# A change to a kernel

A Trainium2 kernel in raw Bass. Each change is traced through the code before it is run; then its result is given, and at the end why.

## The inputs

From the reference program:

~~~python
kernel_name = 'mk_vit_tower_d1_tok_img1024_r4_d2c3ae'
~~~

The reference program's inputs, by name, type and shape:

~~~text
x: float32 [16, 3, 96, 96]
L0_tok_W1: float32 [768, 256]
L0_tok_b1: float32 [256]
L0_tok_W2: float32 [256, 256]
L0_tok_b2: float32 [256]
L0_attn_w_norm_in: float32 [256]
L0_attn_w_norm_out: float32 [256]
L0_attn_router_w1: float32 [256, 128]
L0_attn_router_w2: float32 [128, 3]
L0_attn_router_b2: float32 [3]
L0_attn_ttt_w1: float32 [256, 64]
L0_attn_ttt_b1: float32 [64]
L0_attn_ttt_w2: float32 [64, 32]
L0_attn_ttt_b2: float32 [32]
L0_attn_lambdas: float32 [8]
L0_attn_slr_wq1: float32 [256, 32]
L0_attn_slr_wq2: float32 [256, 32]
L0_attn_slr_wk1: float32 [256, 32]
L0_attn_slr_wk2: float32 [256, 32]
L0_attn_slr_wv: float32 [256, 32]
L0_attn_slr_wo: float32 [32, 256]
L0_attn_slr_lam: float32 []
L0_attn_landmarks: float32 [64, 256]
L0_attn_mix_w: float32 [512, 256]
L0_attn_bus_compress: float32 [256, 128]
L0_attn_bus_expand: float32 [128, 256]
L0_attn_bus_publish: float32 [128, 128]
L0_ffn_W_fc: float32 [1024, 256]
L0_ffn_W_proj: float32 [256, 1024]
~~~

## The kernel

This version passes the check below. Parts that the changes do not touch are left out, as marked.

~~~python
from contextlib import ExitStack
import numpy as np
import concourse.bass as bass
from concourse import mybir
ALU = mybir.AluOpType
ACT = mybir.ActivationFunctionType
F32 = mybir.dt.float32
F32R = mybir.dt.float32r
AX = mybir.AxisListType
P = 128
D = 256
DF = D // P
B = 16
GRID = 6
S = GRID * GRID
# ... lines 16 to 18 left out
DH = 32
SLOTS = 64
BUS = 128
F = 1024
MF = F // P
# ... lines 24 to 29 left out
BETA, THRESHOLD, NUM_STEPS = 0.9, 1.0, 5
G_IMAGES = (10, 6)
G_TILES = (3, 2)
G_FIRST = (0, G_IMAGES[0])
G_TOKENS = tuple(n * S for n in G_IMAGES)
G_AT = (0, G_TOKENS[0])
NG = len(G_IMAGES)
NB = max(G_IMAGES)
NT = sum(G_TILES)
GT = max(G_TOKENS)
TILES = [(g, G_AT[g] + j * (G_TOKENS[g] // G_TILES[g]), G_TOKENS[g] // G_TILES[g])
         for g in range(NG) for j in range(G_TILES[g])]
# ... lines 42 to 48 stand in the diff
PACK_A = B2_AT + D
VEC = 3 * DF + 3 + 1
QK_AT = 0
V_AT = QK_AT + DF * P
R1_AT = V_AT + DF * DH
LW_AT = R1_AT + DF * P
R2_AT = LW_AT + DF * (SLOTS + DH)
# ... lines 56 to 59 left out
PACK_F = DF * F
PACK_P = MF * D
def group_span(g):
    return slice(G_AT[g], G_AT[g] + G_TOKENS[g])
def spike_thresholds():
    f = np.float32
    def count(y):
        mem, spikes = f(0), 0
        for _ in range(NUM_STEPS):
# ... lines 69 to 83 left out
def build(nc, v_d, pw0_d, pw1_d, a_d, b_d, c_d, f_d, p_d, out_d):
    thresholds = spike_thresholds()
    ctx = ExitStack()
    with ctx:
        def sb(name, shape, dtype=F32):
            return ctx.enter_context(nc.sbuf_tensor(name, shape, dtype))
        def sem(name):
            return ctx.enter_context(nc.semaphore(name))
# ... lines 92 to 107 left out
        wf = pw[:, 0:DF * F]
        wp = pw[:, DF * F:DF * F + MF * D]
        wf_hi, wf_lo = sb("wf_hi", [P, DF * F], F32R), sb("wf_lo", [P, DF * F], F32R)
        wp_hi, wp_lo = sb("wp_hi", [P, MF * D], F32R), sb("wp_lo", [P, MF * D], F32R)
# ... lines 112 to 190 left out
        mean = sb("mean", [P, NG, DF, NB])
        row = sb("row", [NB, NG, D])
        h1 = h1p
        stats2 = sb("stats2", [P, NT, 6])
        mv2 = sb("mv2", [P, NT, 2])
        ve2 = sb("ve2", [P, NT])
        rs2 = sb("rs2", [P, NT])
# ... lines 198 to 201 left out
        count, result = xhat, a
        bank = [ctx.enter_context(nc.psum_tensor(f"bank{i}", [P, 512], F32)) for i in range(8)]
        def ps_z(g, m):
            return bank[2 * g + m][:, 0:G_TOKENS[g]]
        XT_BANKS = [6, 0, 6, 2, 2]
        def ps_h(t):
            return bank[4 + t % 2][:, 0:D]
        def ps_xt(t, f):
            return bank[XT_BANKS[t] + f][:, 0:P]
        ps_qk = [bank[0][:, 0:n] for n in G_TOKENS]
# ... lines 212 to 218 stand in the diff
        ps_r = bank[5][:, 0:DF * B].rearrange("p (f b) -> p f b", f=DF)
        ps_hid = bank[5][:, 64:64 + B]
        ps_lg = bank[5][:, 128:128 + 3 * B].rearrange("p (j b) -> p j b", j=3)
        ps_arc = bank[4][0:B, 0:SLOTS]
        ps_arct = bank[4][0:SLOTS, 64:64 + B]
        PT = [[(0, PAIRS_OF[0][0:3]), (1, PAIRS_OF[0][3:])], [(1, PAIRS_OF[1])]]
        def ps_pt(b, n):
            return bank[b][0:PAIR, 0:n * P].rearrange("p (j q) -> p j q", j=n)
        def ps_c(g):
# ... lines 228 to 236 stand in the diff
        def ps_x(t):
            return bank[X_BANKS[t]][:, 0:D]
        def ps_m(g, f):
            return bank[5][:, f * NB:f * NB + G_IMAGES[g]]
        def ps_row(g):
            return bank[5][0:G_IMAGES[g], D:2 * D]
        def ps_yt(t):
            return bank[YT_BANKS[t]][:, 0:D].rearrange("p (f n) -> p f n", f=DF)
        def ps_f(i):
            return bank[FC_BANKS[i % len(FC_BANKS)]][:, 0:G_TOKENS[i // MF]]
        def ps_y(t):
            return bank[Y_BANKS[t]][:, 0:D]
        names = """v_in warm_ready out2_ready row_ready row_taken a_in b_in c_in f_in p_in const_zero const_ready pad_ready lam_ready mixs_ready
        rw2b_ready w1lo_ready pwhi_ready pwlo_ready wfhi_ready wflo_ready wphi_ready wplo_ready
# ... lines 251 to 253 left out
        rexp_ready rden_ready rrec_ready rhid_ready lg_ready lg_added lg_max lg_shift lg_exp lg_sum lg_gsum lg_rec gate_ready
        pfull_ready s_ready smax_ready sh_ready se_ready ssum_ready srec_ready sfac_ready neg_ready
        sp_ready probs_ready pt_ready pt_taken c_ready c_taken arc_ready arcm_ready arcb_ready
# ... lines 257 to 270 left out
        def _(sp_):
# ... lines 272 to 282 left out
            sp_.dma_start(wf[:, :], f_d).then_inc(s["f_in"], 16)
            sp_.dma_start(wp[:, :], p_d).then_inc(s["p_in"], 16)
            for t, (_, t0, n) in enumerate(TILES):
                sp_.wait_ge(s["result_ready"], t + 1)
                sp_.dma_start(out_d[t0:t0 + n, :], result[0:n, t, :]).then_inc(s["out_sem"], 16)
            sp_.wait_ge(s["out_sem"], 16 * NT)
        @block.gpsimd
        def _(pool):
# ... lines 291 to 325 left out
            g_.memset(probs[:, :, :], 0.0).then_inc(s["pad_ready"], 1)
            g_.memset(comb[0:SLOTS, :], 0.0).then_inc(s["pad_ready"], 1)
            for g in range(NG):
                at = Q_AT[g] + G_TOKENS[g]
                g_.memset(qs[:, at:at + HALF - S], 0.0).then_inc(s["pad_ready"], 1)
# ... lines 331 to 339 left out
            def add_residual(t):
                n = TILES[t][2]
                pool.wait_ge(s["out2_ready"], t + 1)
                g_.tensor_tensor(h1p[0:n, t, :], out2[0:n, t, :], h0[0:n, t, :], ALU.add).then_inc(s["h1p_ready"], 1)
# ... lines 344 to 352 left out
            def wf_low(c):
                low_part(wf, wf_hi, wf_lo, c, s["wfhi_ready"], s["wflo_ready"])
            def wp_low(c):
                low_part(wp, wp_hi, wp_lo, c, s["wphi_ready"], s["wplo_ready"])
            def hid_low(i):
                g, m = divmod(i, MF)
                pool.wait_ge(s["square_ready"], i + 1)
                pool.wait_ge(s["hidhi_ready"], i + 1)
                g_.tensor_tensor(hid_lo[:, m, group_span(g)], square[:, i % NBUF, 0:G_TOKENS[g]],
                                 hid_hi[:, m, group_span(g)].bitcast(F32),
                                 ALU.subtract).then_inc(s["hidlo_pool"], 1)
            for t in TILES_OF[0]:
                ln_power(t)
            pool.wait_ge(s["v_in"], 16)
            for f in range(DF):
                g_.tensor_copy(lam_scan[:, f, :], lam[:, f:f + 1].to_broadcast([P, GT])).then_inc(s["lam_ready"], 1)
            pool.wait_ge(s["lam_ready"], DF)
            for f in range(DF):
                g_.memset(lam_scan[:, f, :].rearrange("p (b s) -> p b s", s=S)[:, :, 0:1],
                          0.0).then_inc(s["lam_ready"], 1)
            g_.tensor_scalar(one_minus_lam[:, :], lam, -1.0, 1.0, ALU.mult, ALU.add).then_inc(s["lam_ready"], 1)
            for t in TILES_OF[1]:
# ... lines 375 to 377 left out
                g_.tensor_copy(rw2_b[:, j, :], rw2[:, j:j + 1].to_broadcast([P, P])).then_inc(s["rw2b_ready"], 1)
            pool.wait_ge(s["c_in"], 16)
            pool.wait_ge(s["lam_ready"], 2 * DF + 1)
# ... lines 381 to 407 stand in the diff
        def _(act):
            e = nc.scalar
            act.dma_start(vec[:, :], v_d).then_inc(s["v_in"], 16)
# ... lines 411 to 416 left out
            n1 = K1 * G_TOKENS[1]
# ... lines 418 to 426 left out
            def normed(t):
                n = TILES[t][2]
# ... lines 429 to 431 left out
            def layernorm(t):
                n = TILES[t][2]
                e.activation(a[0:n, t, :], h0[0:n, t, :], ACT.Identity, bias=nm[0:n, t, 0:1],
                             scale=rs[0:n, t, 0:1]).then_inc(s["a_ready"], 1)
# ... lines 436 to 440 left out
            def take_q(g):
                act.wait_ge(s["qk_ready"], g + 1)
                e.activation(qs[:, Q_AT[g]:Q_AT[g] + G_TOKENS[g]], ps_qk[g][0:2 * DH, :], ACT.Copy,
                             scale=float(DH) ** -0.5).then_inc(s["q_taken"], 1)
            def take_v(g):
                act.wait_ge(s["v_ready"], g + 1)
                j0, n = PAIRS_OF[g][0], len(PAIRS_OF[g])
                e.activation(vs[:, j0:j0 + n, :].rearrange("p j d -> p (j d)"), ps_v[g],
                             ACT.Copy).then_inc(s["v_taken"], 1)
            def router_hidden():
                act.wait_ge(s["r_ready"], 1)
                e.activation(rexp[:, :], ps_hid, ACT.Exp, scale=-1.0 / S).then_inc(s["rexp_ready"], 1)
            def exps(g):
                j0, n = PAIRS_OF[g][0], len(PAIRS_OF[g])
                act.wait_ge(s["sh_ready"], g + 1)
                e.activation(se[:, :, j0:j0 + n, :], sh[:, :, j0:j0 + n, :], ACT.Exp).then_inc(s["se_ready"], 1)
            def exp_router():
                act.wait_ge(s["lg_shift"], 1)
                e.activation(lge[:, :, :], lgd[:, :, :], ACT.Exp).then_inc(s["lg_exp"], 1)
            def exp_arc():
                act.wait_ge(s["arcb_ready"], 1)
                e.activation(arc_e[:, :], ps_arc, ACT.Exp, bias=arc_b[:, :],
                             scale=float(D) ** -0.5, accum_out=arc_s[:, :]).then_inc(s["arce_ready"], 1)
            def take_probs(n_, g, part):
                act.wait_ge(s["pt_ready"], n_ + 1)
                b_, js = PT[g][part]
                e.activation(probs_t[:, js[0]:js[0] + len(js), :].rearrange("k j (i q) -> k j i q", i=2),
                             ps_pt(b_, len(js)).rearrange("k j (i q) -> k j i q", i=2)[:, :, :, 0:S],
                             ACT.Copy).then_inc(s["pt_taken"], 1)
            def squares(t):
                n = TILES[t][2]
                act.wait_ge(s["o_ready"], [1, 1, 2, 3, 3][t])
                if t >= 1:
                    act.wait_ge(s["ssq_ready"], t)
                e.activation(sqj[0:n, :], ps_o(t)[0:n, :], ACT.Square, scale=float(D) ** -0.5,
                             accum_out=ssq[0:n, t:t + 1]).then_inc(s["ssq_ready"], 1)
            def take_row(g):
                nb = G_IMAGES[g]
                act.wait_ge(s["row_ready"], g + 1)
                e.activation(row[0:nb, g, :], ps_row(g), ACT.Copy).then_inc(s["row_taken"], 1)
            def take_h1(t):
                n = TILES[t][2]
                act.wait_ge(s["x_ready"], t + 1)
                e.activation(h1[0:n, t, :], ps_x(t)[0:n, :], ACT.Copy).then_inc(s["h1_ready"], 1)
            def f_high(t):
                _, t0, n = TILES[t]
                act.wait_ge(s["yt_ready"], t + 1)
                e.activation(f_hi[:, :, t0:t0 + n], ps_yt(t)[:, :, 0:n], ACT.Copy).then_inc(s["fhi_ready"], 1)
            def high_part(w, hi, c, ready):
                at = slice(c * WC, (c + 1) * WC)
                e.activation(hi[:, at], w[:, at], ACT.Copy).then_inc(ready, 1)
            def relu_of(i):
                g = i // MF
                act.wait_ge(s["fc_ready"], i + 1)
                if i >= NBUF:
                    act.wait_ge(s["square_ready"], i - NBUF + 1)
                e.activation(relu[:, i % NBUF, 0:G_TOKENS[g]], ps_f(i), ACT.Relu).then_inc(s["relu_ready"], 1)
            def hid_high(i):
                g, m = divmod(i, MF)
                act.wait_ge(s["relu_ready"], i + 1)
                e.activation(hid_hi[:, m, group_span(g)], relu[:, i % NBUF, 0:G_TOKENS[g]],
                             ACT.Square).then_inc(s["hidhi_ready"], 1)
# ... lines 503 to 508 left out
            for t in TILES_OF[0]:
# ... lines 510 to 517 left out
            exps(0)
            act.wait_ge(s["lw_ready"], 1)
            e.activation(lmwo_mix[:, :], ps_lw, ACT.Copy).then_inc(s["lw_taken"], 1)
# ... lines 521 to 567 stand in the diff
            def mm_split(out, left, right, start, stop):
                mm(out, left[0], right[1], start=start, stop=False)
                mm(out, left[1], right[0], start=False, stop=False)
                return mm(out, left[0], right[0], start=False, stop=stop)
            def keep_warm(b_, n):
                for _ in range(n):
                    mm(bank[b_][:, :], warm[:, 0:P], warm[:, :], start=True, stop=True)
            def tokenizer_up(g, ks):
                for k in ks:
# ... lines 577 to 580 left out
                    elif k % K1 == 0:
# ... lines 582 to 602 left out
            def transpose_x(t):
                n = TILES[t][2]
                pe.wait_ge(s["xhat_ready"], t + 1)
                before = [None, None, 1, None, 4][t]
                if before:
                    pe.wait_ge(s["xt_act"], before)
                    pe.wait_ge(s["xt_dve"], before)
                transposes(lambda f: ps_xt(t, f), xhat[:, t, :], n).then_inc(s["xt_ready"], 1)
            def queries_keys(g):
                pe.wait_ge(s["xt_act"], TILES_OF[g][-1] + 1)
                pe.wait_ge(s["xt_dve"], TILES_OF[g][-1] + 1)
# ... lines 614 to 620 left out
            def values(g):
                if g >= 1:
                    pe.wait_ge(s["v_taken"], g)
                for jj, j in enumerate(PAIRS_OF[g]):
                    for k in range(DF):
                        last = mm(ps_v[g][:, jj * DH:(jj + 1) * DH], xT[:, k, j * PAIR:(j + 1) * PAIR],
                                  wv[:, k, :], start=(k == 0), stop=(k == DF - 1))
                last.then_inc(s["v_ready"], 1)
            def scores(g):
                pe.wait_ge(s["q_taken"], g + 1)
# ... lines 631 to 636 stand in the diff
                        row = HALF * (b % 2)
                        last = mm(ps_s(g, i)[row:row + HALF, (b - G_FIRST[g]) // 2, :],
                                  qs[i * DH:(i + 1) * DH, q0 + b * S:q0 + b * S + HALF],
                                  ks[i * DH:(i + 1) * DH, b * S:(b + 1) * S], start=True, stop=True)
                    last.then_inc(s["s_ready"], 1)
            def router_up():
                pe.wait_ge(s["route_ready"], 1)
                for k in range(DF):
                    last = mm(ps_hid, rw1[:, k, :], route[:, k, :], start=(k == 0), stop=(k == DF - 1))
                last.then_inc(s["r_ready"], 1)
            def router_logits():
                pe.wait_ge(s["rhid_ready"], 1)
                pe.wait_ge(s["rw2b_ready"], 3)
                for j in range(3):
                    last = mm(ps_lg[:, j, :], rw2_b[:, j, :], rhid[:, :], start=True, stop=True)
                last.then_inc(s["lg_ready"], 1)
            def arc_logits():
                for k in range(DF):
                    last = mm(ps_arc, xT[:, k, S - 1:T:S], lmwo[:, k, 0:SLOTS],
                              start=(k == 0), stop=(k == DF - 1))
                last.then_inc(s["arc_ready"], 1)
            def arc_transpose():
                pe.wait_ge(s["arcp_ready"], 1)
                nc.tensor.transpose(ps_arct, arc_p[:, :], ident[0:B, 0:B]).then_inc(s["arct_ready"], 1)
            def transpose_probs(g):
                pe.wait_ge(s["probs_ready"], 2 * (g + 1))
                if g == 0:
                    pe.wait_ge(s["q_taken"], NG)
                    pe.wait_ge(s["k_taken"], NG)
                    pe.wait_ge(s["v_taken"], NG)
                else:
                    pe.wait_ge(s["pt_taken"], len(PT[0]))
# ... lines 669 to 672 left out
            def context(g):
                pe.wait_ge(s["v_taken"], g + 1)
                pe.wait_ge(s["pt_taken"], len(PT[0]) if g == 0 else len(PT[0]) + len(PT[1]))
                for jj, j in enumerate(PAIRS_OF[g]):
                    last = mm(ps_c(g)[:, jj * PAIR:(jj + 1) * PAIR], vs[:, j, :], probs_t[:, j, :],
                              start=True, stop=True)
                last.then_inc(s["c_ready"], 1)
            def mixer(g, part, tiles=None):
# ... lines 681 to 690 left out
            def mixer_end(g):
                pe.wait_ge(s["c_taken"], g + 1)
                pe.wait_ge(s["arc_taken"], 1)
                for t in TILES_OF[g]:
                    _, t0, n = TILES[t]
                    last = mm(ps_o(t)[0:n, :], comb[:, t0:t0 + n], lmwo_mix[:, :],
                              start=False, stop=True, skip_group_check=True)
                    if t + 1 == NT or O_AT[t + 1][0] != O_AT[t][0]:
                        last.then_inc(s["o_ready"], 1)
            def image_means(g, tiles=None):
# ... lines 701 to 708 left out
                if t == TILES_OF[g][-1]:
                    last.then_inc(s["m_ready"], 1)
            def bus_rows(g):
                pe.wait_ge(s["mean_ready"], g + 1)
                for k in range(DF):
                    last = mm(ps_row(g), mean[:, g, k, 0:G_IMAGES[g]], bus_w[:, k, :],
                              start=(k == 0), stop=(k == DF - 1))
                last.then_inc(s["row_ready"], 1)
            def residual(t):
                n = TILES[t][2]
                pe.wait_ge(s["h1p_ready"], max(t + 1, 2))
                mm(ps_x(t)[0:n, :], ident[0:n, 0:n], h1p[0:n, t, :], start=True, stop=False)
            def bus_spread(g):
                nb = G_IMAGES[g]
                pe.wait_ge(s["row_taken"], g + 1)
                for t in TILES_OF[g]:
                    _, t0, n = TILES[t]
                    at = t0 - G_AT[g]
                    mm(ps_x(t)[0:n, :], image_row[0:nb, at:at + n], row[0:nb, g, :],
                       start=(g > 0), stop=True).then_inc(s["x_ready"], 1)
# ... lines 729 to 735 stand in the diff
            def mlp_up(i):
                g, m = divmod(i, MF)
                if m == 0:
                    pe.wait_ge(s["fhi_ready"], TILES_OF[g][-1] + 1)
                    pe.wait_ge(s["flo_ready"], TILES_OF[g][-1] + 1)
                if i >= len(FC_BANKS):
                    pe.wait_ge(s["relu_ready"], i - len(FC_BANKS) + 1)
                for k in range(DF):
                    at = slice(k * F + m * P, k * F + (m + 1) * P)
                    last = mm_split(ps_f(i), (wf_hi[:, at], wf_lo[:, at]),
                                    (f_hi[:, k, group_span(g)], f_lo[:, k, group_span(g)]),
                                    start=(k == 0), stop=(k == DF - 1))
# ... lines 748 to 753 stand in the diff
                        if i % 3 == 2:
                            pe.wait_ge(s["hidlo_dve"], (i + 1) // 3)
                        else:
                            pe.wait_ge(s["hidlo_pool"], by_pool(i + 1))
                    if m * D % WC == 0 and t == 0:
                        pe.wait_ge(s["wplo_ready"], m * D // WC + 1)
                    at = slice(m * D, (m + 1) * D)
                    last = mm_split(ps_y(t)[0:n, :], (hid_hi[:, m, t0:t0 + n], hid_lo[:, m, t0:t0 + n]),
                                    (wp_hi[:, at], wp_lo[:, at]), start=(m == 0), stop=(m == MF - 1))
                last.then_inc(s["y_ready"], 1)
            pe.wait_ge(s["warm_ready"], 1)
            keep_warm(7, WARM)
# ... lines 766 to 768 left out
            for t in TILES_OF[0]:
# ... lines 770 to 779 left out
            values(0)
            transpose_x(3)
            pe.wait_ge(s["pad_ready"], 2 + NG)
            scores(0)
            transpose_x(4)
            pe.wait_ge(s["h0_ready"], NT)
            pe.wait_ge(s["c_in"], 16)
            for k in range(DF):
                last = mm(ps_lw, lmwo[:, k, :], mix[:, k, :], start=(k == 0), stop=(k == DF - 1))
# ... lines 789 to 850 stand in the diff
            for k in range(KP):
                dve.wait_ge(s["pwhi_ready"], k + 1)
# ... lines 853 to 855 left out
            n1 = K1 * G_TOKENS[1]
# ... lines 857 to 861 left out
            def h0_add(t):
                n = TILES[t][2]
                dve.wait_ge(s["h_ready"], t + 1)
                v.tensor_tensor(h0[0:n, t, :], ps_h(t)[0:n, :], b2[0:n, :], ALU.add).then_inc(s["h0_ready"], 1)
            def h0_stats(t):
                n = TILES[t][2]
# ... lines 868 to 873 left out
            def h0_var(t):
                n = TILES[t][2]
                dve.wait_ge(s["mv_ready"], t + 1)
                v.scalar_tensor_tensor(ve[0:n, t, :], var_scale[0:n, :], mv[0:n, t, 1:2], var_shift[0:n, :],
                                       ALU.mult, ALU.add).then_inc(s["ve_ready"], 1)
            def neg_mean(t):
                n = TILES[t][2]
                dve.wait_ge(s["rs_ready"], t + 1)
                v.tensor_scalar(nm[0:n, t, :], rs[0:n, t, :], mv[0:n, t, 0:1], -1.0,
                                ALU.mult, ALU.mult).then_inc(s["nm_ready"], 1)
            def take_xt(t):
                _, t0, n = TILES[t]
                dve.wait_ge(s["xt_ready"], t + 1)
                v.tensor_scalar(xT[:, 1, t0:t0 + n], ps_xt(t, 1)[:, 0:n], w_in[:, 1:2], None,
                                ALU.mult).then_inc(s["xt_dve"], 1)
            def take_k(g):
                dve.wait_ge(s["qk_ready"], g + 1)
                v.tensor_copy(ks[:, group_span(g)], ps_qk[g][2 * DH:4 * DH, :]).then_inc(s["k_taken"], 1)
            def route_of():
                for f in range(DF):
                    last = v.tensor_reduce(route[:, f, :], xT[:, f, :].rearrange("p (b s) -> p b s", s=S),
                                           AX.X, ALU.add)
                last.then_inc(s["route_ready"], 1)
            def shift_scores(g):
                j0, n = PAIRS_OF[g][0], len(PAIRS_OF[g])
                for i in range(2):
                    dve.wait_ge(s["s_ready"], 2 * g + i + 1)
                    v.tensor_reduce(smax[:, i, j0:j0 + n], ps_s(g, i), AX.X, ALU.max).then_inc(s["smax_ready"], 1)
                for i in range(2):
                    dve.wait_ge(s["smax_ready"], 2 * g + i + 1)
                    last = v.tensor_tensor(sh[:, i, j0:j0 + n, :], ps_s(g, i),
                                           smax[:, i, j0:j0 + n].unsqueeze(2).to_broadcast([P, n, S]),
                                           ALU.subtract)
                last.then_inc(s["sh_ready"], 1)
# ... lines 908 to 914 stand in the diff
                dve.wait_ge(s["ssum_ready"], g + 1)
                v.reciprocal(srec[:, :, j0:j0 + n], ssum[:, :, j0:j0 + n]).then_inc(s["srec_ready"], 1)
# ... lines 917 to 922 stand in the diff
                dve.wait_ge(s["sfac_ready"], g + 1)
                v.tensor_tensor(sp[:, 1, j0:j0 + n, :], se[:, 1, j0:j0 + n, :],
                                sfac[:, j0:j0 + n].unsqueeze(2).to_broadcast([P, n, S]),
                                ALU.mult).then_inc(s["sp_ready"], 1)
                dve.wait_ge(s["sp_ready"], 2 * (g + 1))
                for r in range(2):
                    rows = slice(r * HALF, (r + 1) * HALF)
                    v.tensor_tensor(probs[rows, j0:j0 + n, r * S:(r + 1) * S], sp[rows, 0, j0:j0 + n, :],
                                    sp[rows, 1, j0:j0 + n, :], ALU.add).then_inc(s["probs_ready"], 1)
            def router_hidden():
                dve.wait_ge(s["rexp_ready"], 1)
                v.tensor_scalar(rden[:, :], rexp[:, :], 1.0, None, ALU.add).then_inc(s["rden_ready"], 1)
                dve.wait_ge(s["rden_ready"], 1)
                v.reciprocal(rrec[:, :], rden[:, :]).then_inc(s["rrec_ready"], 1)
                dve.wait_ge(s["rrec_ready"], 1)
                v.scalar_tensor_tensor(rhid[:, :], ps_hid, 1.0 / S, rrec[:, :],
                                       ALU.mult, ALU.mult).then_inc(s["rhid_ready"], 1)
            def router_shift():
                dve.wait_ge(s["lg_ready"], 1)
                v.tensor_tensor(lg[:, :, :], ps_lg.rearrange("p j b -> p b j"),
                                rb2.unsqueeze(1).to_broadcast([P, B, 3]), ALU.add).then_inc(s["lg_added"], 1)
                dve.wait_ge(s["lg_added"], 1)
                v.tensor_reduce(lgm[:, :], lg[:, :, :], AX.X, ALU.max).then_inc(s["lg_max"], 1)
                dve.wait_ge(s["lg_max"], 1)
                v.tensor_tensor(lgd[:, :, :], lg[:, :, :], lgm[:, :].unsqueeze(2).to_broadcast([P, B, 3]),
                                ALU.subtract).then_inc(s["lg_shift"], 1)
            def router_gates():
                dve.wait_ge(s["lg_exp"], 1)
                v.tensor_reduce(lgs[:, :], lge[:, :, :], AX.X, ALU.add).then_inc(s["lg_sum"], 1)
                v.tensor_tensor(gsum[:, :], lge[:, :, 1], lge[:, :, 2], ALU.add).then_inc(s["lg_gsum"], 1)
# ... lines 953 to 956 left out
                v.tensor_tensor(gate[:, :], gsum[:, :], lgr[:, :], ALU.mult).then_inc(s["gate_ready"], 1)
                v.tensor_tensor(p_full[:, :], lge[:, :, 2], lgr[:, :], ALU.mult).then_inc(s["pfull_ready"], 1)
            def arc_shift():
                dve.wait_ge(s["arc_ready"], 1)
                v.tensor_reduce(arc_m[:, :], ps_arc, AX.X, ALU.max).then_inc(s["arcm_ready"], 1)
                dve.wait_ge(s["arcm_ready"], 1)
                v.tensor_scalar(arc_b[:, :], arc_m[:, :], -float(D) ** -0.5, None,
                                ALU.mult).then_inc(s["arcb_ready"], 1)
            def arc_probs():
# ... lines 966 to 968 left out
                v.tensor_scalar(arc_p[:, :], arc_e[:, :], arc_r[:, :], None,
                                ALU.mult).then_inc(s["arcp_ready"], 1)
            def gated_arc():
                dve.wait_ge(s["arct_ready"], 1)
                dve.wait_ge(s["pfull_ready"], 1)
                v.tensor_tensor(comb[0:SLOTS, S - 1:T:S], ps_arct, p_full[0:SLOTS, :],
                                ALU.mult).then_inc(s["arc_taken"], 1)
            def gated_context(g):
                b0, nb = G_FIRST[g], G_IMAGES[g]
                dve.wait_ge(s["gate_ready"], 1)
                dve.wait_ge(s["c_ready"], g + 1)
                v.tensor_tensor(comb[SLOTS:SLOTS + DH, group_span(g)].rearrange("p (b s) -> p b s", s=S),
                                ps_c(g).rearrange("p (b s) -> p b s", s=S),
                                gate[SLOTS:SLOTS + DH, b0:b0 + nb].unsqueeze(2).to_broadcast([DH, nb, S]),
                                ALU.mult).then_inc(s["c_taken"], 1)
            def rms_arg(t):
                n = TILES[t][2]
                dve.wait_ge(s["ssq_ready"], t + 1)
                v.tensor_scalar(rve[0:n, t:t + 1], ssq[0:n, t:t + 1], EPS_RMS, None,
                                ALU.add).then_inc(s["rve_ready"], 1)
            def mixer_out(t):
                n = TILES[t][2]
                dve.wait_ge(s["rr_ready"], t + 1)
                v.scalar_tensor_tensor(rms[0:n, t, :], ps_o(t)[0:n, :], rr[0:n, t:t + 1], w_out[0:n, :],
                                       ALU.mult, ALU.mult).then_inc(s["rms_ready"], 1)
            def mixer_add(t):
# ... lines 995 to 997 left out
                v.tensor_tensor(out2[0:n, t, :], rms[0:n, t, :], a[0:n, t, :], ALU.add).then_inc(s["out2_ready"], 1)
            def take_mean(g):
                nb = G_IMAGES[g]
                dve.wait_ge(s["m_ready"], g + 1)
                v.tensor_scalar(mean[:, g, :, 0:nb],
                                bank[5][:, 0:DF * NB].rearrange("p (f b) -> p f b", f=DF)[:, :, 0:nb],
                                1.0 / S, 0.1, ALU.mult, ALU.mult).then_inc(s["mean_ready"], 1)
            def h1_add(t):
# ... lines 1006 to 1008 left out
                v.tensor_tensor(h1[0:n, t, :], ps_x(t)[0:n, :], h1p[0:n, t, :], ALU.add).then_inc(s["h1_ready"], 1)
            def h1_stats(t):
                n = TILES[t][2]
                dve.wait_ge(s["h1_ready"], t + 1)
                v.bn_stats(stats2[0:n, t, :], h1[0:n, t, :]).then_inc(s["stats2_ready"], 1)
            def h1_moments(t):
                n = TILES[t][2]
                dve.wait_ge(s["stats2_ready"], t + 1)
                v.bn_aggr(mv2[0:n, t, :], stats2[0:n, t, :]).then_inc(s["mv2_ready"], 1)
            def h1_var(t):
                n = TILES[t][2]
                dve.wait_ge(s["mv2_ready"], t + 1)
                v.tensor_scalar(ve2[0:n, t:t + 1], mv2[0:n, t, 1:2], EPS_LN, None, ALU.add).then_inc(s["ve2_ready"], 1)
            def make_yhat(t):
                n = TILES[t][2]
                dve.wait_ge(s["rs2_ready"], t + 1)
                v.tensor_scalar(yhat[0:n, t, :], h1[0:n, t, :], mv2[0:n, t, 0:1], rs2[0:n, t:t + 1],
                                ALU.subtract, ALU.mult).then_inc(s["yhat_ready"], 1)
            def f_low(t):
                _, t0, n = TILES[t]
                dve.wait_ge(s["fhi_ready"], t + 1)
                v.tensor_tensor(f_lo[:, :, t0:t0 + n], ps_yt(t)[:, :, 0:n], f_hi[:, :, t0:t0 + n].bitcast(F32),
                                ALU.subtract).then_inc(s["flo_ready"], 1)
            def square_of(i):
                g = i // MF
# ... lines 1034 to 1036 left out
                elif i >= NBUF:
                    dve.wait_ge(s["hidlo_dve"], (i - NBUF + 1) // 3)
                v.tensor_tensor(square[:, i % NBUF, 0:G_TOKENS[g]], relu[:, i % NBUF, 0:G_TOKENS[g]],
                                relu[:, i % NBUF, 0:G_TOKENS[g]], ALU.mult).then_inc(s["square_ready"], 1)
            def hid_low(i):
                g, m = divmod(i, MF)
                dve.wait_ge(s["square_ready"], i + 1)
                dve.wait_ge(s["hidhi_ready"], i + 1)
# ... lines 1045 to 1062 stand in the diff
            dve.wait_ge(s["const_ready"], 9)
            for i in range(5):
                if i < 3:
# ... lines 1066 to 1085 left out
            h0_var(4)
            take_k(0)
            take_xt(3)
# ... lines 1089 to 1115 stand in the diff
            mixer_out(0)
            rms_arg(2)
            mixer_out(1)
            mixer_add(0)
# ... lines 1120 to 1127 stand in the diff
            h1_var(0)
            h1_moments(1)
            h1_stats(2)
            h1_var(1)
            h1_moments(2)
            h1_var(2)
            make_yhat(0)
# ... lines 1135 to 1176 stand in the diff
        return w.reshape(w.shape[0] // P, P, w.shape[1]).transpose(1, 0, 2)
    def flat(w):
        return chunks(w).reshape(P, -1)
# ... lines 1180 to 1187 left out
    arrays = {
        "vectors": np.concatenate([*cols, lam, rows(i["L0_attn_router_b2"], 3),
                                   rows(i["L0_attn_slr_lam"], 1)], axis=1),
        "patches0_w1": np.concatenate([chunks(i["L0_tok_W1"]), chunks(x)[:, :, 0:G_TOKENS[0]]], axis=2).reshape(P, -1),
        "patches1": chunks(x)[:, :, G_TOKENS[0]:].reshape(P, -1),
# ... lines 1193 to 1212 left out
~~~

## The check

Each version is built for the chip and then run in the instruction-level simulator with its race detector on. The run must end, and the outputs must be finite and agree with the reference within bounds. A version can fail by a data race, a semaphore race, a deadlock, NaN or inf, wrong values, a read of memory that it has not written, or a refusal by the build. The simulator fills memory that was never written with NaN and refuses most reads of bytes that still belong to an earlier tile.

## Change 1, to the kernel above

~~~diff
--- before.py
+++ after.py
@@ -42,7 +42,7 @@
 TILES_OF = [[t for t, tile in enumerate(TILES) if tile[0] == g] for g in range(NG)]
 PAIRS_OF = [range(G_FIRST[g] // 2, (G_FIRST[g] + G_IMAGES[g]) // 2) for g in range(NG)]
 NBUF = 3
-FILL = (1, 2)
+FILL = (4,)
 WARM = 9
 WC = 512
 W2_AT, B2_AT = 0, DF * D
@@ -212,7 +212,7 @@
         ps_v = [bank[1][0:PAIR, 0:len(js) * DH] for js in PAIRS_OF]
         ps_lw = bank[4][0:SLOTS + DH, 0:D]
         ps_pe = bank[5][:, 0:D]
-        ps_bus = bank[4][:, :].rearrange("p (f n) -> p f n", f=DF)
+        ps_bus = bank[5][:, :].rearrange("p (f n) -> p f n", f=DF)
         def ps_s(g, i):
             n = len(PAIRS_OF[g])
             return bank[6 + i][:, 0:n * S].rearrange("p (j k) -> p j k", j=n)
@@ -228,9 +228,9 @@
             return bank[(7, 4)[g]][SLOTS:SLOTS + DH, 0:G_TOKENS[g]]
         O_AT = [(2, 0), (2, D), (3, 0), (6, 0), (6, D)]
         X_BANKS = [2, 0, 3, 6, 7]
-        YT_BANKS = [1, 4, 7, 1, 4]
+        YT_BANKS = [1, 4, 7, 1, 0]
         FC_BANKS = [0, 2, 3]
-        Y_BANKS = [6, 7, 1, 4, 5]
+        Y_BANKS = [4, 5, 6, 7, 4]
         def ps_o(t):
             b_, at = O_AT[t]
             return bank[b_][:, at:at + D]
@@ -381,27 +381,33 @@
             for f in range(DF):
                 g_.tensor_scalar(mix_ssm[:, f, :], mix[:, f, :], one_minus_lam[:, f:f + 1], None,
                                  ALU.mult).then_inc(s["mixs_ready"], 1)
-            for c in range(DF * F // WC):
+            for c in range(3):
                 wf_low(c)
             for t in TILES_OF[0]:
                 rms_power(t)
             for t in TILES_OF[0]:
                 add_residual(t)
-            for c in range(3):
-                wp_low(c)
+            wf_low(3)
+            wp_low(0)
+            wp_low(1)
             ln2_power(0)
             ln2_power(1)
             ln2_power(2)
+            wp_low(2)
+            wp_low(3)
+            hid_low(0)
+            hid_low(1)
             rms_power(3)
             rms_power(4)
-            wp_low(3)
+            hid_low(3)
+            hid_low(4)
             add_residual(3)
             add_residual(4)
-            hid_low(0)
-            hid_low(1)
+            hid_low(6)
+            hid_low(7)
             for t in TILES_OF[1]:
                 ln2_power(t)
-            for i in range(3, NG * MF):
+            for i in range(MF, NG * MF):
                 if i % 3 != 2:
                     hid_low(i)
         @block.scalar
@@ -521,47 +527,51 @@
             act.wait_ge(s["pe_ready"], 1)
             e.activation(pub_exp[:, :], ps_pe, ACT.Copy).then_inc(s["pe_taken"], 1)
             take_q(1)
+            router_hidden()
             take_v(1)
+            act.wait_ge(s["f_in"], 16)
+            high_part(wf, wf_hi, 0, s["wfhi_ready"])
+            exp_arc()
+            take_probs(0, 0, 0)
+            take_probs(1, 0, 1)
+            exp_router()
+            high_part(wf, wf_hi, 1, s["wfhi_ready"])
+            layernorm(0)
+            high_part(wf, wf_hi, 2, s["wfhi_ready"])
+            layernorm(1)
+            layernorm(2)
+            high_part(wf, wf_hi, 3, s["wfhi_ready"])
+            for t in TILES_OF[0]:
+                squares(t)
             act.wait_ge(s["bus_ready"], 1)
             e.activation(bus_w[:, :, :], ps_bus, ACT.Copy).then_inc(s["bus_taken"], 1)
-            act.wait_ge(s["f_in"], 16)
-            high_part(wf, wf_hi, 0, s["wfhi_ready"])
-            take_probs(0, 0, 0)
-            take_probs(1, 0, 1)
-            high_part(wf, wf_hi, 1, s["wfhi_ready"])
-            router_hidden()
+            act.wait_ge(s["p_in"], 16)
+            high_part(wp, wp_hi, 0, s["wphi_ready"])
+            high_part(wp, wp_hi, 1, s["wphi_ready"])
             exps(1)
-            high_part(wf, wf_hi, 2, s["wfhi_ready"])
-            exp_arc()
-            exp_router()
-            layernorm(0)
-            high_part(wf, wf_hi, 3, s["wfhi_ready"])
-            act.wait_ge(s["p_in"], 16)
-            layernorm(1)
-            layernorm(2)
-            for t in TILES_OF[0]:
-                squares(t)
-            take_probs(2, 1, 0)
             layernorm(3)
-            layernorm(4)
-            for c in range(MF * D // WC):
-                high_part(wp, wp_hi, c, s["wphi_ready"])
             take_row(0)
+            high_part(wp, wp_hi, 2, s["wphi_ready"])
             for t in TILES_OF[0]:
                 take_h1(t)
+            high_part(wp, wp_hi, 3, s["wphi_ready"])
+            layernorm(4)
+            take_probs(2, 1, 0)
             f_high(0)
-            squares(3)
             f_high(1)
-            squares(4)
             f_high(2)
-            for i in range(NG * MF):
+            for i in range(MF):
                 relu_of(i)
                 hid_high(i)
-                if i == 2:
-                    take_row(1)
-                if i == 6:
-                    f_high(3)
-                    f_high(4)
+                if i == 1:
+                    squares(3)
+                    squares(4)
+            take_row(1)
+            f_high(3)
+            f_high(4)
+            for i in range(MF, NG * MF):
+                relu_of(i)
+                hid_high(i)
         @block.tensor
         def _(pe):
             mm = nc.tensor.matmul
@@ -631,6 +641,7 @@
                 pe.wait_ge(s["k_taken"], g + 1)
                 if g >= 1:
                     pe.wait_ge(s["sh_ready"], g)
+                    pe.wait_ge(s["c_taken"], g)
                 q0 = Q_AT[g] - G_AT[g]
                 for i in range(2):
                     for b in range(G_FIRST[g], G_FIRST[g] + G_IMAGES[g]):
@@ -729,7 +740,7 @@
             def transpose_y(t):
                 n = TILES[t][2]
                 pe.wait_ge(s["yhat_ready"], t + 1)
-                before = [None, None, None, 1, 2][t]
+                before = [None, None, None, 1, None][t]
                 if before:
                     pe.wait_ge(s["flo_ready"], before)
                 transposes(lambda f: ps_yt(t)[:, f, :], yhat[:, t, :], n).then_inc(s["yt_ready"], 1)
@@ -748,6 +759,12 @@
                 last.then_inc(s["fc_ready"], 1)
             def mlp_down(t):
                 g, t0, n = TILES[t]
+                if t == 1:
+                    pe.wait_ge(s["row_taken"], 2)
+                elif t == 2:
+                    pe.wait_ge(s["h1_ready"], 4)
+                elif t == 4:
+                    pe.wait_ge(s["result_ready"], 1)
                 for m in range(MF):
                     if t == TILES_OF[g][0]:
                         i = MF * g + m
@@ -789,62 +806,62 @@
             last.then_inc(s["lw_ready"], 1)
             mm(ps_pe, publish_t, expand, start=True, stop=True).then_inc(s["pe_ready"], 1)
             queries_keys(1)
-            values(1)
             pe.wait_ge(s["lw_taken"], 1)
             pe.wait_ge(s["pe_taken"], 1)
+            arc_logits()
+            router_up()
+            values(1)
+            mixer(0, 0, [0])
+            transpose_probs(0)
+            router_logits()
+            mixer(0, 0, [1])
+            context(0)
+            mixer(0, 0, [2])
+            mixer(0, 1, [0])
+            arc_transpose()
+            mixer(0, 1, [1, 2])
+            mixer_end(0)
+            pe.wait_ge(s["lg_added"], 1)
             for f in range(DF):
                 last = mm(ps_bus[:, f, :], compress_t[:, f * P:(f + 1) * P], pub_exp[:, :],
                           start=True, stop=True)
             last.then_inc(s["bus_ready"], 1)
-            mixer(0, 0, [0])
-            transpose_probs(0)
             scores(1)
+            keep_warm(0, FILL[0])
             pe.wait_ge(s["bus_taken"], 1)
-            arc_logits()
-            mixer(0, 0, [1])
-            router_up()
-            mixer(0, 0, [2])
-            router_logits()
-            mixer(0, 1, [0, 1])
-            pe.wait_ge(s["sh_ready"], 2)
-            context(0)
-            mixer(0, 1, [2])
-            arc_transpose()
-            mixer_end(0)
-            mixer(1, 0)
-            transpose_probs(1)
-            mixer(1, 1, [3])
-            pe.wait_ge(s["lg_added"], 1)
             image_means(0)
             residual(0)
             bus_rows(0)
-            context(1)
             residual(1)
             residual(2)
             bus_spread(0)
-            mixer(1, 1, [4])
-            mixer_end(1)
+            pe.wait_ge(s["sh_ready"], 2)
+            mixer(1, 0)
+            transpose_probs(1)
             transpose_y(0)
             transpose_y(1)
-            keep_warm(0, FILL[0])
+            mixer(1, 1, [3])
             transpose_y(2)
-            keep_warm(2, FILL[1])
+            context(1)
+            mixer(1, 1, [4])
             pe.wait_ge(s["wflo_ready"], DF * F // WC)
             for i in range(MF):
                 mlp_up(i)
-                if i == 1:
+                if i == 0:
+                    mixer_end(1)
+                if i == 6:
                     image_means(1)
-                if i == 2:
-                    bus_rows(1)
-                if i == 3:
-                    bus_spread(1)
-                if i == 6:
-                    transpose_y(3)
-                    transpose_y(4)
+            bus_rows(1)
+            mlp_down(0)
+            bus_spread(1)
+            mlp_down(1)
+            mlp_down(2)
+            transpose_y(3)
+            transpose_y(4)
             for i in range(MF, 2 * MF):
                 mlp_up(i)
-            for t in range(NT):
-                mlp_down(t)
+            mlp_down(3)
+            mlp_down(4)
         @block.vector
         def _(dve):
             v = nc.vector
@@ -908,7 +925,7 @@
             def scan(g, f):
                 v.tensor_tensor_scan(ssm[:, f, group_span(g)], lam_scan[:, f, 0:G_TOKENS[g]],
                                      xT[:, f, group_span(g)], 0.0, ALU.mult, ALU.add).then_inc(s["ssm_ready"], 1)
-            def make_probs(g):
+            def probs_factors(g):
                 j0, n = PAIRS_OF[g][0], len(PAIRS_OF[g])
                 dve.wait_ge(s["se_ready"], g + 1)
                 v.tensor_reduce(ssum[:, :, j0:j0 + n], se[:, :, j0:j0 + n, :], AX.X, ALU.add).then_inc(s["ssum_ready"], 1)
@@ -917,6 +934,8 @@
                 dve.wait_ge(s["srec_ready"], g + 1)
                 v.tensor_scalar(sfac[:, j0:j0 + n], srec[:, 1, j0:j0 + n], neg_lam[:, :], None,
                                 ALU.mult).then_inc(s["sfac_ready"], 1)
+            def make_probs(g):
+                j0, n = PAIRS_OF[g][0], len(PAIRS_OF[g])
                 v.tensor_tensor(sp[:, 0, j0:j0 + n, :], se[:, 0, j0:j0 + n, :],
                                 srec[:, 0, j0:j0 + n].unsqueeze(2).to_broadcast([P, n, S]),
                                 ALU.mult).then_inc(s["sp_ready"], 1)
@@ -1045,18 +1064,23 @@
                 v.tensor_tensor(hid_lo[:, m, group_span(g)], square[:, i % NBUF, 0:G_TOKENS[g]],
                                 hid_hi[:, m, group_span(g)].bitcast(F32),
                                 ALU.subtract).then_inc(s["hidlo_dve"], 1)
-            def spikes(t):
-                n = TILES[t][2]
-                dve.wait_ge(s["y_ready"], t + 1)
-                v.tensor_scalar(count[0:n, t, :], ps_y(t)[0:n, :], thresholds[0], None,
-                                ALU.is_gt).then_inc(s["count_ready"], 1)
-                for j in range(1, NUM_STEPS):
+            def spike_step(t, j):
+                n = TILES[t][2]
+                if j == 0:
+                    dve.wait_ge(s["y_ready"], t + 1)
+                    v.tensor_scalar(count[0:n, t, :], ps_y(t)[0:n, :], thresholds[0], None,
+                                    ALU.is_gt).then_inc(s["count_ready"], 1)
+                elif j < NUM_STEPS:
                     dve.wait_ge(s["count_ready"], NUM_STEPS * t + j)
                     v.scalar_tensor_tensor(count[0:n, t, :], ps_y(t)[0:n, :], thresholds[j],
                                            count[0:n, t, :], ALU.is_gt, ALU.add).then_inc(s["count_ready"], 1)
-                dve.wait_ge(s["count_ready"], NUM_STEPS * (t + 1))
-                v.scalar_tensor_tensor(result[0:n, t, :], count[0:n, t, :], 1.0 / NUM_STEPS,
-                                       h1[0:n, t, :], ALU.mult, ALU.add).then_inc(s["result_ready"], 1)
+                else:
+                    dve.wait_ge(s["count_ready"], NUM_STEPS * (t + 1))
+                    v.scalar_tensor_tensor(result[0:n, t, :], count[0:n, t, :], 1.0 / NUM_STEPS,
+                                           h1[0:n, t, :], ALU.mult, ALU.add).then_inc(s["result_ready"], 1)
+            def spikes(t, first=0, end=NUM_STEPS + 1):
+                for j in range(first, end):
+                    spike_step(t, j)
             dve.wait_ge(s["v_in"], 16)
             v.tensor_scalar(neg_lam[:, :], slr_lam, -1.0, None, ALU.mult).then_inc(s["neg_ready"], 1)
             dve.wait_ge(s["a_in"], 16)
@@ -1089,27 +1113,26 @@
             neg_mean(4)
             shift_scores(0)
             take_xt(4)
-            dve.wait_ge(s["lam_ready"], 2 * DF + 1)
             dve.wait_ge(s["xt_act"], NT)
             dve.wait_ge(s["xt_dve"], NT)
+            route_of()
+            dve.wait_ge(s["neg_ready"], 1)
+            probs_factors(0)
+            take_k(1)
+            dve.wait_ge(s["pad_ready"], 2 + NG)
+            arc_shift()
+            make_probs(0)
+            router_hidden()
+            dve.wait_ge(s["lam_ready"], 2 * DF + 1)
             scan(0, 0)
+            router_shift()
             scan(0, 1)
-            dve.wait_ge(s["neg_ready"], 1)
-            dve.wait_ge(s["pad_ready"], 2 + NG)
-            make_probs(0)
-            take_k(1)
-            route_of()
-            shift_scores(1)
-            router_hidden()
-            arc_shift()
-            scan(1, 0)
-            scan(1, 1)
-            router_shift()
             arc_probs()
             router_gates()
             gated_context(0)
             gated_arc()
-            make_probs(1)
+            scan(1, 0)
+            scan(1, 1)
             dve.wait_ge(s["b_in"], 16)
             rms_arg(0)
             rms_arg(1)
@@ -1120,8 +1143,10 @@
             mixer_out(2)
             mixer_add(1)
             mixer_add(2)
+            shift_scores(1)
             take_mean(0)
-            gated_context(1)
+            probs_factors(1)
+            make_probs(1)
             h1_stats(0)
             h1_moments(0)
             h1_stats(1)
@@ -1135,42 +1160,54 @@
             make_yhat(1)
             make_yhat(2)
             f_low(0)
+            f_low(1)
+            f_low(2)
+            gated_context(1)
+            square_of(0)
+            square_of(1)
             rms_arg(3)
-            f_low(1)
+            square_of(2)
             rms_arg(4)
-            f_low(2)
+            hid_low(2)
             mixer_out(3)
+            square_of(3)
             mixer_out(4)
             mixer_add(3)
+            square_of(4)
             mixer_add(4)
-            square_of(0)
+            square_of(5)
+            hid_low(5)
+            square_of(6)
+            square_of(7)
             take_mean(1)
-            square_of(1)
-            square_of(2)
-            hid_low(2)
+            spikes(0, 0, 2)
             h1_add(3)
             h1_add(4)
             h1_stats(3)
+            spikes(0, 2, 3)
+            h1_moments(3)
             h1_stats(4)
-            h1_moments(3)
+            h1_var(3)
             h1_moments(4)
-            h1_var(3)
+            spikes(0, 3, 4)
             h1_var(4)
-            square_of(3)
             make_yhat(3)
-            square_of(4)
+            spikes(0, 4)
             make_yhat(4)
-            square_of(5)
-            hid_low(5)
-            square_of(6)
+            spikes(1)
             f_low(3)
             f_low(4)
-            for i in range(7, NG * MF):
+            later = [(2, j) for j in range(NUM_STEPS + 1)]
+            for i in range(MF, NG * MF):
                 square_of(i)
                 if i % 3 == 2:
                     hid_low(i)
-            for t in range(NT):
-                spikes(t)
+                elif later:
+                    spike_step(*later.pop(0))
+            for t, j in later:
+                spike_step(t, j)
+            spikes(3)
+            spikes(4)
 def lay_out(i):
     def chunks(w):
         w = np.asarray(w)
~~~

### Trace

1. The hunks, in order:
   - `FILL` becomes `(4,)`.
   - `ps_bus` moves from bank 4 to bank 5.
   - `YT_BANKS` becomes `[1, 4, 7, 1, 0]` and `Y_BANKS` becomes `[4, 5, 6, 7, 4]`.
   - gpsimd: `wf_low`, `wp_low`, `hid_low`, `rms_power` and `add_residual` are interleaved anew.
   - scalar: `router_hidden`, `take_probs`, `exp_*`, `squares`, the `bus_w` copy, `layernorm`, `take_h1`, `f_high` and `relu_of` are reordered.
   - tensor: `scores(g>=1)` gains a `c_taken` wait; `transpose_y(4)` loses its `flo_ready` wait; `mlp_down` gains waits for t = 1, 2, 4; the main sequence is reordered.
   - vector: `make_probs` is split into `probs_factors` and `make_probs`; `spikes` is split into steps; the order changes.

2. Constants. `G_IMAGES = (10, 6)` gives `PAIRS_OF = [0..4], [5..7]`. Token counts are 360 and 216, and tiles 0-2 and 3-4 belong to groups 0 and 1. `PT = [[(0, 3 pairs), (1, 2 pairs)], [(1, 3 pairs)]]`, so the group 1 probabilities are transposed into bank 1, columns 0:384. `ps_c(0)` is bank 7, partitions 64:96; `ps_c(1)` is bank 4, partitions 64:96, columns 0:216.

3. Does `ps_bus` on bank 5 overwrite something still read? Earlier users are `ps_pe` (`pe_taken` is waited for), `ps_hid` and `ps_lg`. PE waits `lg_added >= 1`. On DVE that addition comes after `rhid`, and `rhid` is made after ACT's `rexp`. `lg_added` therefore covers the reads of `ps_hid` and of `ps_lg`. Afterwards `pe.wait_ge(s["bus_taken"], 1)` precedes `image_means(0)`. This closes.

4. Does `keep_warm(0, 4)` hit live bank 0 data? `ps_pt(0, 3)` was last there. `context(0)` waits `pt_taken` 2 earlier on PE, and `transpose_probs(0)` waited for `q_taken` and `k_taken` of both groups. This closes.

5. `scores(1)` writes banks 6 and 7. Bank 7 held `ps_c(0)`, and the new `c_taken >= 1` covers its reader. `sh_ready >= 1` covers `ps_s(0, *)`. `mixer(1, 0)` writes bank 6 after `sh_ready >= 2`. This closes.

6. Deadlock on the early part?
   - DVE `router_hidden` needs `rexp`, from ACT after `take_q(1)`, which needs `router_up`. PE issues that before `mixer(0, 0, [0])`.
   - DVE `scan(0, 0)` precedes `router_shift`, and PE passes `mixer(0, 0, [0])`. `transpose_probs(0)` needs ACT `take_v(1)`, reached after `router_hidden`. Then `router_logits` serves `router_shift`.
   - `scan(0, 1)` follows it, then `gated_context(0)` and `gated_arc` feed `mixer_end(0)`.
   - ACT `squares` precede the bus copy, and `exps(1)` follows it. DVE reaches `shift_scores(1)` after `mixer_add(2)`, which needs no later ACT work.

   No cycle is seen in the printed lines.

7. Does the reordered PE sequence keep bank 1 safe? The new lines are `mixer(1, 0)`, `transpose_probs(1)`, `transpose_y(0)`, `transpose_y(1)`. `transpose_probs(1)` fills bank 1, columns 0:384. Its reader is ACT `take_probs(2, 1, 0)`, which reads `ps_pt(1, 3)` and increments `pt_taken` to 3. `transpose_y(0)` writes `ps_yt(0)`, which is bank 1, columns 0:256. Its waits are `yhat_ready >= 1` and nothing more, because `before` is None at t = 0.

8. Could `yhat_ready >= 1` imply that `take_probs(2, 1, 0)` is done? `make_yhat(0)` waits `rs2_ready`. DVE ahead of it runs `h1_stats(0..2)`, which need ACT `take_h1(0..2)`. Pool's `ln2_power(0)` comes after `wp_low(1)`, and ACT's second `wp` piece also comes early. On ACT the order is `take_h1` three times, `high_part(wp, 3)`, `layernorm(4)`, `take_probs(2, 1, 0)`, `f_high(0)`. Every ACT increment that the chain to `make_yhat(0)` shows lies ahead of `take_probs(2, 1, 0)`. The first PE wait on `pt_taken` 3 is in `context(1)`, which is now placed after `transpose_y(2)`. The old order had `context(1)` before `transpose_y(0)`. So the PE write to bank 1 and the ACT read of it have no order. The Trainium skill page on PSUM says that TensorE writing while ScalarE reads the same bank and quadrant is a collision, and that the hardware does not arbitrate. The finding stands. The left-out body of `transpose_probs` likely adds no wait for its own reader.

9. Bank 4 in the same stretch: `transpose_y(1)` writes `ps_yt(1)`, bank 4, columns 0:256, on all partitions. `context(1)` then writes `ps_c(1)`, bank 4, partitions 64:96, columns 0:216. Are `f_high(1)` and `f_low(1)` done by then? `context(1)` waits only `v_taken` 2 and `pt_taken` 3. ACT raises `pt_taken` to 3 at `take_probs(2, 1, 0)`, directly before `f_high(0)` and `f_high(1)`. DVE's `f_low(1)` waits `fhi_ready` 2, later still. Nothing makes `context(1)` wait for `fhi_ready` or `flo_ready`; those waits stand in `mlp_up(0)`, after it. PE can thus write over the transposed `yhat` of tile 1 while ACT or DVE reads it, or before. This is a second unordered pair, and it would also spoil values.

10. The remaining bank moves:
    - `ps_yt(2)` in bank 7 follows `sh_ready >= 2`, which closes the read of `ps_s(1, 1)`.
    - `mlp_down(0)` in bank 4 follows `mixer_end(1)` with `c_taken` 2 and the `flo_ready` waits.
    - `mlp_down(1)` in bank 5 waits `row_taken` 2.
    - `mlp_down(2)` in bank 6 waits `h1_ready` 4, which covers `ps_x(3)`.
    - `transpose_y(4)` in bank 0 follows `mlp_down(0)`, whose hidden activations rest on `relu_of(6)`, the last group 0 reader of that bank.
    - `mlp_down(4)` reuses bank 4 after `result_ready` 1.

    These close.

11. Later progress. DVE `square_of(3)` wants Pool `hid_low(0)`, which Pool reaches after `wp_low(3)`. Pool `rms_power(3)` wants `rms_arg(3)`, placed after `square_of(1)`, and ACT `squares(3)` comes after `hid_high(1)`. PE `mixer_end(1)` after `mlp_up(0)` wants `gated_context(1)`, which DVE issues before `square_of(0)`. `take_mean(1)` wants `image_means(1)`, after `mlp_up(6)`, and that needs only `relu_ready` 4. No cycle appears.

12. Weighing: the build has no new illegal operand, and no deadlock shows. Both faults come from moving `context(1)` behind the `transpose_y` calls, and with it the `pt_taken` 3 wait. The bank 1 pair is met first and is unordered on every schedule; the bank 4 pair follows. The detector should report a data race in PSUM before any output is compared.

Verdict before the run: it fails with a data race (chance of passing: 4 in 100).

### Result

The version failed with a data race.

~~~text
PsumBankConflict: PSUM bank conflict (core 0): Activation READ(bank1) and the earlier PE WRITE(bank1) both use PSUM bank 1, partitions 0-31, and nothing orders them: the earlier instruction is PE instruction #218 and engine Activation is only synchronized with PE instructions through #216.
Prior Instruction I-738 :  PE Matmult out=[dt.float32@bank1_set+128:[[512, 128], [1, 120]]] in=[dt.float32@ident_set:[[128, 120], [1, 120]], dt.float32@rms_set+128:[[1280, 120], [1, 128]]] start_tensor_calc=True stop_tensor_calc=True is_transpose=True tile_size=(128, 128) tile_position=(0, 0)  update:S[yt_ready]++1
Current Instruction I-332 : ACT Activation wait:S[pt_ready]>=3 out=[dt.float32@probs_t_set+360:[[576, 72], [1, 216]]] in=[dt.float32@bank1_set:[[512, 72], [64, 6], [1, 36]], 0, 1, 0] func=ActivationFunctionType.Copy  update:S[pt_taken]++1
~~~

## Trying a fix

Steps 7 and 8 found it: PE #218 is `transpose_y(0)`, and the Activation is `take_probs(2, 1, 0)`, which waits `pt_ready` 3 and reads bank 1. Ordering is known only through #216. Step 9's bank 4 pair needs its own wait. Both waits retain the new order.

~~~diff
--- before.py
+++ after.py
@@ -839,8 +839,10 @@
             mixer(1, 0)
             transpose_probs(1)
+            pe.wait_ge(s["pt_taken"], len(PT[0]) + len(PT[1]))
             transpose_y(0)
             transpose_y(1)
             mixer(1, 1, [3])
             transpose_y(2)
+            pe.wait_ge(s["flo_ready"], 2)
             context(1)
             mixer(1, 1, [4])
~~~

`pt_taken` 3 puts the bank 1 read before `transpose_y(0)`. `flo_ready` 2 covers `f_low(1)` and, through `fhi_ready` 2, `f_high(1)` before `context(1)` writes bank 4. Neither wait closes a cycle: ACT needs only `transpose_probs(1)` for the first, and DVE reaches `f_low(1)` before `gated_context(1)`. The remaining risk is a later bank or buffer conflict that the first stop hid, or a left-out wait; the printed lines show none. Chance of passing: 82 in 100.

The patched version passed the check.

The pass confirms the wait on `pt_taken`; `flo_ready` 2 was not tested alone, nor was the patched version run on a chip. The patch cures both pairs and keeps the new order, giving up overlap: `transpose_y(1)`, in bank 4, is held for the bank 1 read too. In the forecast, "ACT needs only `transpose_probs(1)`" is too narrow: `take_h1(2)`, earlier on ACT, waits `x_ready` 3, which `bus_spread(0)`, earlier on PE, supplies.

## Why change 1 failed

The rule is that a PE write and another engine's access to the same PSUM bank and quadrant must be ordered; here the read had to come first, because it needs what `transpose_probs(1)` wrote. In the passing kernel `context(1)`, with its `pt_taken` 3 wait, stood before `transpose_y(0)`, and `mixer_end(1)` waited `c_taken` 2 before `transpose_y(1)`.

A chip could be harmed too: the transposes write columns 0:120 and 128:248, inside the span 0:384 still to be read, and the Trainium skill's PSUM page says colliding accesses are not arbitrated.

The trace in hindsight. The forecast made before the failing run was right. Steps 7 and 8 decided it: bank 1, no `pt_taken` 3 wait before `transpose_y(0)`, and the read late on ACT.

Step 3 is false in "Earlier users are `ps_pe`", `ps_hid` and `ps_lg`: `ps_h(t)` also uses bank 5 for tiles 1 and 3. `pe.wait_ge(s["h0_ready"], NT)` covers those reads. Step 10's list of the remaining bank moves is incomplete: `mlp_down(3)` moves from bank 4 to bank 7. That move closes too: `transpose_y(4)`, earlier on PE, waits `yhat_ready` 5, which comes after `h1_add(4)` has read `ps_x(4)`, and `mlp_up(0)` waits `flo_ready` 3 for the readers of `ps_yt(2)`.

Step 9's bank 4 pair follows from the printed waits, but the run stopped at bank 1 and did not report it. The patched version orders that pair too.

Steps 6 and 11 rested partly on left-out bodies such as `mixer` and the head of `square_of`. The failing run stopped at the race; the patched version, with its two added waits, ran to the end, so no deadlock lay behind it there.

To carry over. When a consumer such as `context(1)` is moved later on PE, list the waits it carried and check each PE write that now precedes it for a PSUM bank whose reader only those waits covered. Then check the moved consumer's own output bank against the writes it now follows.
